# A change to a kernel

A Trainium2 kernel in raw Bass. Each change is traced through the code before it is run; then its result is given, and at the end why.

## The inputs

From the reference program:

~~~python
kernel_name = 'mk_adaln_d1_jaxref_r8_7fcaa9'
~~~

The reference program's inputs, by name, type and shape:

~~~text
L0_attn_x: float32 [8, 256, 256]
L0_attn_W_qkv: float32 [8192, 256]
L0_attn_W_z: float32 [4096, 256]
L0_attn_W_b: float32 [32, 256]
L0_attn_W_a: float32 [32, 256]
L0_attn_conv_w: float32 [8192, 4]
L0_attn_dt_bias: float32 [32]
L0_attn_A_log: float32 [32]
L0_attn_norm_w: float32 [128]
L0_attn_W_out: float32 [256, 4096]
L0_ffn_w_gate: float32 [256, 1024]
L0_ffn_w_up: float32 [256, 1024]
L0_ffn_w_down: float32 [1024, 256]
L0_c: float32 [8, 256]
L0_wmod: float32 [256, 1536]
~~~

## The kernel

This version passes the check below. Parts that the changes do not touch are left out, as marked.

~~~python
from collections import namedtuple
from contextlib import ExitStack
import concourse.bass as bass
from concourse import mybir
ALU = mybir.AluOpType
ACT = mybir.ActivationFunctionType
AXX = mybir.AxisListType.X
F32 = mybir.dt.float32
F16 = mybir.dt.float16
P = 128
HP = P // 2
B, T, C = 8, 256, 256
# ... lines 13 to 16 left out
CK = C // P
BG = 2
NB = B // BG
CH = T // P
TL = BG * CH
TOK = BG * T
U = TL * PV
NT = B * CH
STEPS = NK * NB
LOOP = 2 * NB
LEVELS = (2, 4, 8, 16, 32, 64)
NL = len(LEVELS)
# ... lines 29 to 38 left out
W_SCALE = 64.0
Y_SCALE = P ** 0.5 / (2.0 * W_SCALE * W_SCALE)
# ... lines 41 to 44 left out
def adaln_deltanet_ffn(nc, x, wh, nw, wba, dtb, alog, wgate, wup, wdown, cT, wmod, out):
    with ExitStack() as ctx:
        def sb(name, shape, dt=F32):
            return ctx.enter_context(nc.sbuf_tensor(name, shape, dt))
        S = {}
        def sig(name):
            if name not in S:
                S[name] = ctx.enter_context(nc.semaphore(name))
            return S[name]
        def need(eng, name, count):
            if count <= 0:
                return
            eng.wait_ge(sig(name), count)
        bank = [ctx.enter_context(nc.psum_tensor(f"bank{i}", [P, 512], F32)) for i in range(8)]
# ... lines 59 to 72 left out
        y_acc = sb("y_acc", [P, NT, C])
# ... lines 74 to 81 left out
        kn = sb("kn", [P, 2, TL, P])
# ... lines 83 to 90 left out
        at, e_raw = ae[:, 0], ae[:, 1]
        lt, gt = at[:, 0], at[:, 1]
        e_b = sb("e_b", [P, U, P + 1])
        b_le = sb("b_le", [P, U, P])
        pt = sb("pt", [P, 2, U, P])
# ... lines 96 to 114 left out
        def flat(ap):
            return ap.rearrange("p u s -> p (u s)")
# ... lines 117 to 123 left out
        setup_pt = pt[:].rearrange("p r u s -> p (r u s)")
        wmod_late = flat(e_raw)
        def wmod_cols(kk, i):
            if kk == 0:
                return setup_pt[:, i * C:i * C + C]
            return setup_pt[:, (6 + i) * C:(7 + i) * C] if i < 2 else wmod_late[:, (i - 2) * C:(i - 1) * C]
        small = b_le[:].rearrange("p u s -> p (u s)")
        wba_sb = small[:, 0:CK * 2 * NV].rearrange("p (k h) -> p k h", k=CK)
# ... lines 132 to 134 left out
        cT_sb = small[:, 256:256 + CK * B].rearrange("p (k b) -> p k b", k=CK)
        c_th = small[:, 272:272 + CK * B].rearrange("p (k b) -> p k b", k=CK)
        silu_c = f_small[:, 0:CK * B].rearrange("p (k b) -> p k b", k=CK)
# ... lines 138 to 141 left out
        gate_raw, g_abs = (flat(tt[0:B])[:, i * 2 * C:i * 2 * C + 2 * C].rearrange("p (h c) -> p h c", h=2) for i in range(2))
        gate_rows, g_sign = (flat(go[0:B])[:, i * 2 * C:i * 2 * C + 2 * C].rearrange("p (h c) -> p h c", h=2) for i in range(2))
# ... lines 144 to 146 left out
        log_coarse, log_fine = (sol[:, i].rearrange("p (b h t v) -> p b t h v", b=NB, t=TL, v=PV) for i in (1, 2))
        rank_parts = inv[:].rearrange("p r u s -> p (r u s)").rearrange("p (b k s) -> p b k s", b=NB, k=RANK)
        rank_store = nc.dram_tensor("rank_store", (P, NB, RANK, P), F16, kind="Internal").ap()
        def rank_rows(r, side):
            return (moving, standing)[side][HP:HP + 2 * RANK, r].rearrange("p u s -> p (u s)")
        gate_store = nc.dram_tensor("gate_store", (B, 2 * C), F32, kind="Internal").ap()
        wg_raw = w_raw[:, 0:WCOLS]
        cc_flat = cc[:].rearrange("p i t -> p (i t)")
        wu_raw = cc_flat
        wd_sb = ae[:].rearrange("p i u s -> p (i u s)").rearrange("p (f c) -> p f c", c=C)
        wg_parts = [w16[:, 0, a].rearrange("p (k n) -> p k n", k=CK) for a in range(2)]
        wu_flat = [moving[:].rearrange("p r u s -> p (r u s)"), yl[:, 0:2].rearrange("p l u s -> p (l u s)")]
# ... lines 159 to 165 stand in the diff
        f_gate = flat(b_le[:])
        f_h = [flat(e_b[:])[:, 0:1024], kn[:].rearrange("p r t s -> p (r t s)")]
        f_s = [o[:].rearrange("p t v d -> p (t v d)"), flat(osq[:]), flat(zth[:]), flat(zg[:])]
        f_adj, f_part, f_keep = (yl[:, i].rearrange("p u s -> p (u s)").rearrange("p (i n) -> p i n", i=PLANES)
                                 for i in (2, 3, 4))
        f_two = flat(yl[:, 5])[:, 0:512].rearrange("p (i n) -> p i n", i=2)
        yo = [sol[:, 4][:, 0:C], sol[:, 4][:, C:2 * C]]
# ... lines 173 to 176 left out
        x_t = x.rearrange("(n t p) c -> n p t c", p=P, t=TL)
# ... lines 178 to 180 left out
        def head(s):
            return s.hp * 2 + s.i // NB
        def blk(s):
            return s.i % NB
        def par(s):
            return (s.i // NB) % 2
# ... lines 187 to 193 left out
        def over_tiles(ap):
            return ap.unsqueeze(1).unsqueeze(1).broadcast_to([P, TL, PV, P])
# ... lines 196 to 225 left out
        def _(sp):
            sp.dma_start(cT_sb, cT).then_inc(sig("x_dma_0"), 16)
            sp.dma_start(x_in[0], x_t[0]).then_inc(sig("x_dma_0"), 16)
            sp.dma_start(setup_pt[:, 0:2 * C], wmod[:, 0, 0:2 * C]).then_inc(sig("cond_dma"), 16)
            sp.dma_start(setup_pt[:, 6 * C:8 * C], wmod[:, 1, 0:2 * C]).then_inc(sig("cond_dma"), 16)
            sp.dma_start(x_in[1], x_t[1]).then_inc(sig("x_dma_1"), 16)
            sp.dma_start(w_raw[:, 0:ZCOL], wh[0][:, 0:ZCOL]).then_inc(sig("w_dma"), 16)
            for b in range(2, NB):
                sp.dma_start(x_in[b], x_t[b]).then_inc(sig(f"x_dma_{b}"), 16)
# ... lines 235 to 239 left out
            sp.dma_start(setup_pt[:, 2 * C:6 * C], wmod[:, 0, 2 * C:]).then_inc(sig("setup_dma"), 16)
            sp.dma_start(wmod_late, wmod[:, 1, 2 * C:]).then_inc(sig("setup_dma"), 16)
# ... lines 242 to 250 left out
            def load_rank(n):
                need(sp, "e_ps", (n - 1) * 2)
                hp_, b_ = n // NB, n % NB
# ... lines 254 to 260 left out
            sp.dma_start(gate_store, gate_rows.rearrange("p h c -> p (h c)")).then_inc(sig("gate_dma"), 16)
            for n in range(2, STEPS):
                load_rank(n)
                if n % NB == 0 and n // NB + 1 < NK:
                    load_weights(n // NB + 1, n // NB + 1)
            sp.wait_ge(sig("w_lo"), NK * 4)
            sp.wait_ge(sig("wc"), NK)
# ... lines 268 to 277 stand in the diff
            sp.wait_ge(sig("ql"), STEPS)
# ... lines 279 to 285 stand in the diff
            sp.wait_ge(sig("ah"), STEPS)
            sp.wait_ge(sig("eb"), STEPS)
# ... lines 288 to 302 stand in the diff
                sp.wait_ge(sig(f"out_dma_{i}"), NT // 2 * 16)
        @block.gpsimd
        def _(pool):
# ... lines 306 to 343 left out
            def layernorm_rstd(b):
                ts = slice(b * TL, b * TL + TL)
                pool.wait_ge(sig("ln_aggr"), (b + 1) * TL)
                gp.tensor_tensor(ve[:, ts], mv[:, ts, 1], eps[:, 0:TL], ALU.add).then_inc(sig("ln_eps"), 1)
# ... lines 348 to 356 left out
            gp.memset(e_b[:], 0.0).then_inc(cst, 1)
# ... lines 358 to 389 left out
            def scaled_low(s):
                n = N(s)
                need(pool, "ush", n + 1)
                gp.tensor_tensor(us16[:, 1], us, us16[:, 0], ALU.subtract).then_inc(sig("usl"), 1)
# ... lines 394 to 407 left out
            def decay_beta(s):
# ... lines 409 to 413 left out
                gp.tensor_tensor(e_b[:, :, 1:P + 1], e_raw, b_le[:], ALU.mult).then_inc(sig("eb"), 1)
            def gate_output(s):
                n = N(s)
                need(pool, "zg", n * 2 + 2)
                need(pool, "oo", n + 1)
                need(pool, "o0", n + 1)
                need(pool, "oss", n + 1)
                gp.tensor_tensor(flat(osq[:]), o[:].rearrange("p t v d -> p (t v d)"), flat(zg[:]),
                                 ALU.mult).then_inc(sig("zo"), 1)
            def low_half(s):
# ... lines 424 to 426 left out
                gp.tensor_tensor(a_lo[:, ring(s)], at, a_hi[:], ALU.subtract).then_inc(sig("al"), 1)
            def output_scale(s):
                n = N(s)
                need(pool, "oss", n + 1)
                need(pool, "osc", n * 2)
                need(pool, "n2m", n + 1)
                gp.tensor_tensor(osc[:, 0], oss[:], n2m[:, blk(s), 1].unsqueeze(2).broadcast_to([P, TL, PV]),
                                 ALU.add).then_inc(sig("osc"), 1)
                need(pool, "osc", n * 2 + 1)
                need(pool, "go", n)
                gp.tensor_tensor(osc[:, 1].rearrange("p t v -> p (t v)"), osc[:, 0].rearrange("p t v -> p (t v)"),
                                 mhalf[:, 0:U], ALU.pow).then_inc(sig("osc"), 1)
            def scaled_output(s):
                n = N(s)
                need(pool, "osc", n * 2 + 2)
                need(pool, "zo", n + 1)
                need(pool, "gt_ps", n * 2)
                if n == 0:
                    pool.wait_ge(sig("gate_dma"), 32)
                gp.tensor_tensor(go[:], osq[:],
                                 osc[:, 1].rearrange("p t v -> p (t v)").unsqueeze(2).broadcast_to([P, U, P]),
                                 ALU.mult).then_inc(sig("go"), 1)
            def unit_system(s):
                n = N(s)
                need(pool, "at", n + 1)
                need(pool, "h_ps", (n - 1) * 2)
                gp.affine_select(out=a1[:, ring(s)], in_=at, compare_op=ALU.not_equal, fill=1.0, base=0,
                                 pattern=[[0, U], [1, P]], channel_multiplier=-1).then_inc(sig("a1"), 1)
            def first_inverse(s):
                n = N(s)
                need(pool, "a1", n + 1)
                need(pool, "tm_ps", (n - 1) * 2)
                gp.tensor_tensor(invT[:, ring(s)], maskT1[:].unsqueeze(1).broadcast_to([P, U, P]), a1[:, ring(s)],
                                 ALU.mult).then_inc(sig("it"), 1)
# ... lines 461 to 467 stand in the diff
                r_ = slice(j % 8, j % 8 + 1)
                gp.tensor_tensor(f_ve[:, r_], f_mv[:, j % 8, 1:2], eps[:, 0:1], ALU.add).then_inc(sig("ln_eps"), 1)
                pool.wait_ge(sig("ln_eps"), NB + j + 1)
                gp.tensor_tensor(f_rstd[:, r_], f_ve[:, r_], mhalf[:, 0:1], ALU.pow).then_inc(sig("ln_rstd"), 1)
            def hidden_low(j):
                b, ts = j // TL, slice(j % TL * P, j % TL * P + P)
                pool.wait_ge(sig("f_hi"), j + 1)
                gp.tensor_tensor(h16[:, 1, :, b, ts], h_f[:, j % 4], h16[:, 0, :, b, ts], ALU.subtract).then_inc(sig("f_lo"), 1)
            def add_residual(j):
                pool.wait_ge(sig("yo_mul"), j + 1)
                gp.tensor_tensor(yo[j % 2], yo[j % 2], y_acc[:, j], ALU.add).then_inc(sig("yo_ready"), 1)
            def body(s0, s1, s2, s3):
                if s3:
                    gate_output(s3)
# ... lines 482 to 487 stand in the diff
                    low_half(s1)
                if s2:
                    scaled_low(s2)
                if s0:
                    queries_low(s0)
                if s3:
                    scaled_output(s3)
                if s0:
                    split_weights(s0)
                    if N(s0) > 0:
                        key_norm(s0)
                    masked_beta(s0)
# ... lines 500 to 522 stand in the diff
            all_steps(pool, body, last_bodies)
            for u in range(UNITS):
                if u >= 3:
                    add_residual(u - 3)
                if 0 < u < NT - 3:
                    hidden_low(u + 3)
                if u + 5 < NT:
                    add_input(u + 5)
# ... lines 531 to 534 left out
        def _(pe):
# ... lines 536 to 540 left out
            def modulation_columns(dst, kinds):
                for k in range(CK):
                    for i_, i in enumerate(kinds):
                        for kk in range(CK):
                            ins = m(dst[:, (k * 2 + i_) * B:(k * 2 + i_ + 1) * B], wmod_cols(kk, i)[:, k * P:k * P + P],
                                    silu_c[:, kk, :], start=(kk == 0), stop=(kk == CK - 1))
# ... lines 547 to 549 left out
            modulation_columns(bank[7][:, 288:320], (0, 1))
            def turn_input(b):
# ... lines 552 to 554 left out
                for k in range(CK):
                    need(pe, "hT", ((b - 2) * CK + k + 1) * BG)
                    for t in range(TL):
                        ins = tr(bank[b % 2 * 2 + k][:, t * P:t * P + P], xn[b % 2][:, t, k * P:k * P + P], ident[:])
                    ins.then_inc(sig("xnT_ps"), 1)
            def gate_products(b):
                pe.wait_ge(sig("hT"), (b + 1) * CK * BG)
# ... lines 562 to 570 left out
            m(bank[7][:, 256:256 + 2 * NV], ones[0:1, :], rows).then_inc(sig("rows_ps"), 1)
            pe.wait_ge(sig("rows_upper"), NL)
# ... lines 573 to 590 left out
            pe.wait_ge(sig("hT"), NB * CK * BG)
            def rank_sums():
                pe.wait_ge(sig("g_log"), 3 + 2 * NB)
# ... lines 594 to 599 left out
            def decay_sums():
# ... lines 601 to 605 left out
                m(bank[7][:], gt[:], gl).then_inc(sig("cum_ps"), 1)
# ... lines 607 to 612 left out
            def project(i, s):
# ... lines 614 to 617 left out
                split_product(bP[i % 2][:],
                              [[weights(s, a, c * QCOLS + i * P, c * QCOLS + i * P + P) for a in range(2)] for c in range(CK)],
                              [[h16[:, a, c, blk(s), :] for a in range(2)] for c in range(CK)]).then_inc(sig("proj_ps"), 1)
# ... lines 621 to 627 left out
            def z_rows(h, s):
# ... lines 629 to 634 left out
                ins.then_inc(sig("z_ps"), 1)
# ... lines 636 to 659 left out
            def turn_normed(s):
# ... lines 661 to 663 left out
                ins.then_inc(sig("knt_ps"), 1)
# ... lines 665 to 830 left out
            def body(s0, s1, s2, s3):
# ... lines 832 to 884 left out
                if s0:
                    need(pe, "vv", N(s0) * 2)
# ... lines 887 to 910 left out
                if s2:
                    second_output(s2)
                if s1:
# ... lines 914 to 919 stand in the diff
                    level_left(4, s1)
                    level_right(4, s1)
                if s3:
# ... lines 923 to 927 left out
                    key_query(s0)
                    key_key(s0)
                if s1:
# ... lines 931 to 945 stand in the diff
                for k in range(CK):
                    c_ = (j % 2) * C + k * P
                    ins = tr(bk[:, c_:c_ + P], xn_f[:, j % 8, k * P:k * P + P], ident[:])
                ins.then_inc(sig("f_xnT_ps"), 1)
            def expand(bk, parts, u):
                b, q, hh = u // TL, u // 2, u % 2
                ts = slice(q % BG * T, q % BG * T + T)
                for p_ in range(PLANES):
                    cols_ = slice(p_ * C + hh * P, p_ * C + hh * P + P)
                    ins = split_product(bk[p_ // 2][:, (p_ % 2) * T:(p_ % 2) * T + T],
                                        [[parts[a][:, k, cols_] for a in range(2)] for k in range(CK)],
                                        [[h16[:, a, k, b, ts] for a in range(2)] for k in range(CK)])
                    if p_ % 2:
                        yield ins
            def gate(u):
# ... lines 961 to 969 stand in the diff
                need(pe, "f_silu", (u - 1) * 2)
                for ins in expand(bank[2 + u % 2 * 2:4 + u % 2 * 2], wg_parts, u):
                    ins.then_inc(sig("gate_ps"), 1)
# ... lines 973 to 979 stand in the diff
            def down_part(j, hh, first, last):
                bk = bank[j % 2] if j >= NT - 4 else bank[0]
                u = j // 2 * 2 + hh
# ... lines 983 to 988 left out
                for p_ in range(PLANES):
                    ins = m(bk[:, (j % 2) * C:(j % 2) * C + C], s_[:, p_, j % 2 * P:j % 2 * P + P], wd_sb[:, 2 * p_ + hh, :],
# ... lines 991 to 996 left out
            def last_bodies(s0, s1, s2, s3):
                if not s2:
                    gate(1)
# ... lines 1000 to 1027 stand in the diff
                if 0 < u and u + 1 < UNITS:
                    gate(u + 1)
                    up(u + 1)
                if 0 < u < NT - 3:
                    turn_hidden(u + 3)
# ... lines 1033 to 1038 left out
        def _(act):
# ... lines 1040 to 1056 left out
            for b in range(NB):
                for k in range(CK):
                    act.wait_ge(sig("xnT_ps"), b * CK + k + 1)
                    for g in range(BG):
                        s_ = b * BG + g
                        A(hT[:, b, k, g * T:g * T + T], bank[b % 2 * 2 + k][:, g * T:g * T + T], ACT.Identity,
                          scale=modT[:, k * 6 + 1, s_:s_ + 1], bias=modT[:, k * 6, s_:s_ + 1]).then_inc(sig("hT"), 1)
                act.wait_ge(sig("hT"), (b + 1) * CK * BG)
# ... lines 1065 to 1072 left out
            A(expA, bank[7][:, 256 + NV:256 + 2 * NV], ACT.Exp).then_inc(sig("rows_ready"), 1)
            A(dtb_b, bank[7][:, 256:256 + NV], ACT.Copy).then_inc(sig("rows_ready"), 1)
# ... lines 1075 to 1079 left out
            def rank_high():
                for i in range(2):
                    act.wait_ge(sig("cum_ps"), i + 1)
                    A(rank_parts[:, :, 2 * i], bank[4 + i][:].rearrange("p (b s) -> p b s", s=P), ACT.Copy).then_inc(sig("logs_read"), 1)
            def level_start():
                act.wait_ge(sig("same_ps"), 1)
                for u in range(U):
                    A(yl[:, :, u], ident16[:].unsqueeze(1).broadcast_to([P, NL, P]), ACT.Copy).then_inc(sig("yl_ready"), 1)
            def gates_kept():
                act.wait_ge(sig("mod_ps"), 1)
                A(gate_raw, bank[4][0:B, :].rearrange("p (h c) -> p h c", h=2), ACT.Copy).then_inc(sig("mod_copied"), 1)
# ... lines 1091 to 1129 left out
            def keys_normed(s):
# ... lines 1131 to 1134 left out
                for t in range(TL):
                    A(kn[:, ring(s), t], bB[0][:, t * P:t * P + P], ACT.Copy, scale=rn[:, t:t + 1]).then_inc(sig("kn"), 1)
# ... lines 1137 to 1147 left out
            def cross_kept(s):
# ... lines 1149 to 1152 left out
                A(kx16[:, ring(s), 0].rearrange("p g i s -> p (g i) s"), grid(bB[1]), ACT.Copy,
                  scale=1.0 / KQ_SCALE).then_inc(sig("kx"), 1)
            def values_turned(p_, s):
# ... lines 1156 to 1159 left out
                A(v[:, ring(s), :, p_], grid(bB[p_]), ACT.Copy).then_inc(sig("vv"), 1)
# ... lines 1161 to 1165 left out
            def high_half(s):
# ... lines 1167 to 1169 left out
                A(a_hi[:], at, ACT.Copy).then_inc(sig("ah"), 1)
            def inverse_odds(s):
# ... lines 1172 to 1175 left out
                A(odds(inv[:, ring(s)]), ident16[:].rearrange("p (b h) -> p b h", h=2)[:, :, 1].unsqueeze(1)
                  .broadcast_to([P, U, HP]), ACT.Copy).then_inc(sig("io"), 1)
            def inverse_left(l, s):
                need(act, "left_ps", N(s) * NL + l + 1)
                A(lefts(inv[:, ring(s)], l), halves(bL[0], l), ACT.Copy).then_inc(sig("x_ready"), 1)
            def inverse_right(l, s):
                need(act, "right_ps", N(s) * NL + l + 1)
                need(act, "left_ps", N(s) * NL + l + 1)
                A(rights(invT[:, ring(s)], l), halves(bL[1], l), ACT.Copy).then_inc(sig("xt_ready"), 1)
            def level_rows_last(s):
# ... lines 1186 to 1189 left out
                A(yl[HP:P, YL, :, 0:HP], bL[0][HP:P, :].rearrange("p (u s) -> p u s", s=HP), ACT.Copy,
                  scale=-1.0).then_inc(sig("yt"), 1)
# ... lines 1192 to 1220 left out
            def first_output(s):
# ... lines 1222 to 1224 left out
                A(o[:].rearrange("p (g c) v d -> p g c (v d)", c=CH)[:, :, 0, :],
                  bS[0][:].rearrange("p (g n) -> p g n", g=BG), ACT.Copy).then_inc(sig("o0"), 1)
# ... lines 1227 to 1247 left out
            def z_tanh(h, s):
                n = N(s)
                need(act, "z_ps", n * 2 + h + 1)
# ... lines 1251 to 1258 left out
            def gate_weights_high():
                act.wait_ge(sig("w_dma"), (NK + 1) * 16)
                need(act, "y_ps", (STEPS - NB) * 2)
                need(act, "z_ps", (STEPS - NB) * 2)
# ... lines 1263 to 1265 left out
            def up_weights_high(lo, hi):
                act.wait_ge(sig("wu_dma"), 16)
                need(act, "e_ps", STEPS * 2)
                for q in range(lo, hi):
                    qs_ = slice(q * 512, q * 512 + 512)
                    A(wu_flat[0][:, qs_], wu_raw[:, qs_], ACT.Copy, scale=W_SCALE).then_inc(sig("w_hi"), 1)
            def hidden_turned(j):
                b, g, ts = j // TL, j // CH, slice(j % TL * P, j % TL * P + P)
                act.wait_ge(sig("f_xnT_ps"), j + 1 if j >= TL else (j // 2 + 1) * 2)
                need(act, "f_lo", j - 3)
# ... lines 1276 to 1283 stand in the diff
                      bias=modT[:, k * 6 + 3, g:g + 1]).then_inc(sig("f_hT"), 1)
                act.wait_ge(sig("f_hT"), (j + 1) * CK)
                A(h16[:, 0, :, b, ts], h_f[:, j % 4], ACT.Copy).then_inc(sig("f_hi"), 1)
            def gate_silu(u):
                if u == 0:
                    act.wait_ge(sig("f_w_lo"), 8)
                    act.wait_ge(sig("eb"), STEPS)
                need(act, "f_h", u * 2)
                for hf in range(2):
                    act.wait_ge(sig("gate_ps"), u * 2 + hf + 1)
                    A(f_gate[:, hf * 512:hf * 512 + 512], bank[2 + u % 2 * 2 + hf][:], ACT.Silu,
                      scale=1.0 / W_SCALE).then_inc(sig("f_silu"), 1)
# ... lines 1296 to 1299 left out
            def body(s0, s1, s2, s3):
# ... lines 1301 to 1364 left out
                        level_start()
                    keys_normed(s0)
                if s2:
# ... lines 1368 to 1373 stand in the diff
                    inverse_left(4, s1)
                    inverse_right(4, s1)
                    level_rows_last(s1)
# ... lines 1377 to 1380 left out
                    z_tanh(1, s1)
                if s0:
                    high_half(s0)
# ... lines 1384 to 1409 stand in the diff
            for u in range(UNITS):
                if u + 1 < UNITS:
                    gate_silu(u + 1)
                if 0 < u < NT - 3:
                    hidden_turned(u + 3)
# ... lines 1415 to 1417 left out
        def _(dve):
            V = nc.vector
            def silu_condition():
                dve.wait_ge(sig("silu_c"), 1)
                V.tensor_scalar(c_th, c_th, 1.0, 0.5, ALU.add, ALU.mult).then_inc(sig("silu_c"), 1)
# ... lines 1423 to 1431 left out
            def layernorm(b):
                dve.wait_ge(sig("ln_rstd"), b + 1)
                need(dve, "xnT_ps", (b - 1) * CK)
# ... lines 1435 to 1438 left out
            def modulation(part, src):
                modT_k = modT[:].rearrange("p (k m) b -> p k m b", m=6)
                dve.wait_ge(sig("modT_ps"), part + 1)
                V.tensor_copy(modT_k[:, :, 3 * part:3 * part + 2],
                              src.rearrange("p (k i b) -> p k i b", k=CK, i=2)).then_inc(sig("modT_copied"), 1)
                dve.wait_ge(sig("modT_copied"), part + 1)
                plus = modT_k[:, :, 3 * part + 1]
                V.tensor_scalar(plus, plus, 1.0, None, ALU.add).then_inc(sig("modT_ready"), 1)
            def level_masks():
                dve.wait_ge(sig("same_ps"), 1)
                dve.wait_ge(sig("same_ends"), 2)
                V.tensor_copy(same[:, 1:5].rearrange("p l s -> p (l s)"), bank[6][:]).then_inc(sig("same_ready"), 1)
                V.tensor_copy(same[:, 5:7].rearrange("p l s -> p (l s)"), bank[7][:, 0:2 * P]).then_inc(sig("same_ready"), 1)
                dve.wait_ge(sig("same_ready"), 2)
                V.tensor_tensor(mask[:], same[:, 0:7], same[:, 1:8], ALU.subtract).then_inc(sig("mask_steps"), 1)
            def level_masks_diagonal():
                dve.wait_ge(sig("mask_steps"), 3)
                V.tensor_tensor(mask[:], mask[:], ident16[:].unsqueeze(1).broadcast_to([P, 7, P]), ALU.add).then_inc(sig("mask_done"), 1)
# ... lines 1457 to 1460 left out
            def guard_gates():
# ... lines 1462 to 1465 left out
                V.tensor_scalar(g_sign, g_sign, -1.0, None, ALU.add).then_inc(sig("gate_rows"), 1)
# ... lines 1467 to 1470 left out
            def decay_columns():
                dve.wait_ge(sig("ba_ps"), NB)
                for i in range(2):
                    V.tensor_copy(ba[:, 8 * i:8 * i + 8], bank[4 + i][:].rearrange("p (t h) -> p t h", h=2 * NV)).then_inc(sig("ba_done"), 1)
# ... lines 1475 to 1477 left out
                V.tensor_tensor(av, av, dtb_b.unsqueeze(1).broadcast_to([P, NT, NV]), ALU.add).then_inc(sig("ba_done"), 1)
# ... lines 1479 to 1481 left out
            def decay_logs():
                dve.wait_ge(sig("ba_exp"), 2)
                V.tensor_scalar(ba_one, ba_one, 1.0, None, ALU.add).then_inc(sig("ba_done"), 1)
                dve.wait_ge(sig("ba_done"), 5)
                dve.wait_ge(sig("ba_exp"), 3)
                V.tensor_tensor(ba_dt, ba_dt, ba_neg, ALU.add).then_inc(sig("ba_done"), 1)
# ... lines 1488 to 1493 left out
                V.tensor_scalar(log_part, glog, LOG_GRID, None, ALU.add).then_inc(sig("g_log"), 1)
                dve.wait_ge(sig("g_log"), 3)
                five = lambda ap: ap.rearrange("p (b t) (h v) -> p b t h v", t=TL, v=PV)
                for b in range(NB):
                    V.tensor_scalar(log_coarse[:, b], five(log_part)[:, b], -LOG_GRID, None,
                                    ALU.add).then_inc(sig("g_log"), 1)
                dve.wait_ge(sig("g_log"), 3 + NB)
# ... lines 1501 to 1531 left out
            def convolve(i, j, s):
# ... lines 1533 to 1539 left out
                V.scalar_tensor_tensor(dst, src, wc[:, par(s), i, 3 - j:4 - j], dst, ALU.mult,
                                       ALU.add).then_inc(sig(f"conv{i}"), 1)
            def squared_norms(i, s):
                n = N(s)
                need(dve, f"sq{i}", n + 1)
                V.tensor_reduce(n2[:, blk(s), i], sq[:, i], AXX, ALU.add).then_inc(sig("n2"), 1)
# ... lines 1546 to 1557 left out
            def cross_low(s):
                need(dve, "kx", N(s) + 1)
                V.scalar_tensor_tensor(kx16[:, ring(s), 1].rearrange("p g i s -> p (g i) s"), grid(bB[1]), 1.0 / KQ_SCALE,
                                       kx16[:, ring(s), 0].rearrange("p g i s -> p (g i) s"), ALU.mult,
                                       ALU.subtract).then_inc(sig("kxl"), 1)
            def decayed_keys(s):
# ... lines 1564 to 1568 left out
                V.tensor_tensor(at.rearrange("p (t v) s -> p t v s", v=PV),
                                e_b[:, :, 0:P].rearrange("p (t v) s -> p t v s", v=PV),
                                grid(bB[0]).unsqueeze(2).broadcast_to([P, TL, PV, P]), ALU.mult).then_inc(sig("at"), 1)
            def decayed_queries(s):
# ... lines 1573 to 1576 left out
                V.tensor_tensor(pt[:, ring(s)].rearrange("p (t v) s -> p t v s", v=PV),
                                e_b[:, :, 1:P + 1].rearrange("p (t v) s -> p t v s", v=PV),
                                grid(bB[1]).unsqueeze(2).broadcast_to([P, TL, PV, P]), ALU.mult).then_inc(sig("pt"), 1)
            def first_inverse(s):
# ... lines 1581 to 1583 left out
                V.tensor_tensor(evens(inv[:, ring(s)]), bB[0][:].rearrange("p (u b) -> p u b", u=U),
                                mask[:, 0].rearrange("p (b h) -> p b h", h=2)[:, :, 0].unsqueeze(1).broadcast_to([P, U, HP]),
                                ALU.mult).then_inc(sig("iv"), 1)
# ... lines 1587 to 1604 left out
            def second_rest(s):
                n = N(s)
                need(dve, "ks_ps", n + 1)
                if n == 0:
                    dve.wait_ge(sig("cols_ready"), COLS_READY)
                need(dve, "u1_ps", n)
                for g in range(BG):
                    for p_ in range(PV):
                        c_, t = (g * PV + p_) * P, 2 * g + 1
                        V.scalar_tensor_tensor(rr[:, c_:c_ + P], bS[1][:, c_:c_ + P],
                                               col(NEGP, s, t, p_), v[:, ring(s), t, p_],
                                               ALU.mult, ALU.add).then_inc(sig("rr"), 1)
            def second_output(s):
# ... lines 1618 to 1622 left out
                V.tensor_tensor(o[:].rearrange("p (g c) v d -> p g c (v d)", c=CH)[:, :, 1, :],
                                bS[0][:].rearrange("p (g n) -> p g n", g=BG), qs.rearrange("p (g n) -> p g n", g=BG),
                                ALU.add).then_inc(sig("oo"), 1)
            def output_sums(s):
                n = N(s)
                need(dve, "osq", n + 1)
                need(dve, "osc", (n - 1) * 2 + 1)
                V.tensor_reduce(oss[:].rearrange("p t v -> p (t v)"), osq[:], AXX, ALU.add).then_inc(sig("oss"), 1)
            def z_gate(h, s):
# ... lines 1632 to 1634 left out
                V.scalar_tensor_tensor(zg[:, 2 * h:2 * h + 2].rearrange("p t d -> p (t d)"),
                                       zth[:, 2 * h:2 * h + 2].rearrange("p t d -> p (t d)"), 1.0, bP[h][:],
                                       ALU.add, ALU.mult).then_inc(sig("zg"), 1)
            def output_low(h, s):
                n = N(s)
                need(dve, "gh", n * 2 + h + 1)
                V.scalar_tensor_tensor(goT16[:, 1, 4 * h:4 * h + 4], grid(bP[h]), nw_sb[:, 0:1],
                                       goT16[:, 0, 4 * h:4 * h + 4], ALU.mult, ALU.subtract).then_inc(sig("gw"), 1)
            def add_output(h, s):
                n = N(s)
                need(dve, "y_ps", n * 2 + h + 1)
                dst = y_acc[:, blk(s) * TL + 2 * h:blk(s) * TL + 2 * h + 2].rearrange("p t c -> p (t c)")
                if head(s) == 0:
                    V.tensor_copy(dst, bP[h][:]).then_inc(sig("ya"), 1)
                else:
                    need(dve, "ya", (n - NB) * 2 + h + 1)
                    V.tensor_tensor(dst, dst, bP[h][:], ALU.add).then_inc(sig("ya"), 1)
            def gate_weights_low(q):
                dve.wait_ge(sig("w_hi"), NK * 8 + q + 1)
                qs_ = slice(q * 512, q * 512 + 512)
                V.scalar_tensor_tensor(w16[:, 0, 1, qs_], wg_raw[:, qs_], W_SCALE, w16[:, 0, 0, qs_], ALU.mult,
                                       ALU.subtract).then_inc(sig("f_w_lo"), 1)
            def up_weights_low(q):
                dve.wait_ge(sig("w_hi"), NK * 8 + 4 + q + 1)
                need(dve, "left_ps", STEPS * NL)
                need(dve, "right_ps", STEPS * NL)
                qs_ = slice(q * 512, q * 512 + 512)
                V.scalar_tensor_tensor(wu_flat[1][:, qs_], wu_raw[:, qs_], W_SCALE, wu_flat[0][:, qs_], ALU.mult,
# ... lines 1663 to 1670 stand in the diff
                need(dve, "ln_rstd", NB + j - 7 if j > 7 else 0)
                V.bn_stats(f_stats[:, j % 8], y_acc[:, j]).then_inc(sig("ln_stats"), 1)
                dve.wait_ge(sig("ln_stats"), NT + j + 1)
                V.bn_aggr(f_mv[:, j % 8], f_stats[:, j % 8]).then_inc(sig("ln_aggr"), 1)
            def hidden_normed(j):
                dve.wait_ge(sig("ln_rstd"), NB + j + 1)
                if j == 0:
                    dve.wait_ge(sig("f_w_lo"), 4)
                need(dve, "f_xnT_ps", j - 7)
                V.tensor_scalar(xn_f[:, j % 8], y_acc[:, j], f_mv[:, j % 8, 0:1], f_rstd[:, j % 8:j % 8 + 1],
                                ALU.subtract, ALU.mult).then_inc(sig("xn"), 1)
            def hidden_product(u):
                need(dve, "f_abs", u - 1)
                need(dve, "f_s", u - 1)
                if u == 1:
                    dve.wait_ge(sig("knt_ps"), STEPS)
                for hf in range(2):
                    hs = slice(hf * 512, hf * 512 + 512)
                    dve.wait_ge(sig("f_silu"), u * 2 + hf + 1)
                    dve.wait_ge(sig("up_ps"), u * 2 + hf + 1)
                    V.tensor_tensor(f_h[u % 2][:, hs], f_gate[:, hs], bank[6 + hf][:], ALU.mult).then_inc(sig("f_h"), 1)
# ... lines 1692 to 1698 left out
            def count(u):
                dve.wait_ge(sig("f_adj"), u * 3 + 3)
                V.scalar_tensor_tensor(f_part[:, 0:2], f_adj[:, 1:3], -1.0, f_two, ALU.add,
                                       ALU.add).then_inc(sig("f_part"), 1)
# ... lines 1703 to 1717 left out
            def gate_down(j):
# ... lines 1719 to 1721 left out
                bk = bank[j % 2] if j >= NT - 4 else bank[0]
                V.tensor_tensor(yo[j % 2], bk[:, (j % 2) * C:(j % 2) * C + C], gates_f[:, j // CH],
                                ALU.mult).then_inc(sig("yo_mul"), 1)
            def body(s0, s1, s2, s3):
# ... lines 1726 to 1733 left out
                if s0:
# ... lines 1735 to 1738 left out
                    convolve(1, 1, s0)
                    convolve(1, 2, s0)
                    convolve(1, 3, s0)
                    if N(s0) == 0:
# ... lines 1743 to 1748 stand in the diff
                    convolve(2, 3, s0)
                    convolve(3, 1, s0)
                if s1:
# ... lines 1752 to 1757 stand in the diff
                if s3:
                    output_low(0, s3)
                if s0:
                    convolve(3, 3, s0)
                    if N(s0) == 0:
                        step_columns()
# ... lines 1764 to 1771 stand in the diff
                if s3:
                    output_low(1, s3)
# ... lines 1774 to 1786 stand in the diff
                        modulation(1, bank[5][:, 0:32])
                        guard_gates()
                        dve.wait_ge(sig("mask_done"), 2)
# ... lines 1790 to 1793 left out
                    decayed_queries(s0)
                    decayed_keys(s0)
                if s1:
# ... lines 1797 to 1823 stand in the diff
                    second_output(s2)
                    output_sums(s2)
# ... lines 1826 to 1831 stand in the diff
                    gate_down(u - 3)
                if u + 5 < NT:
                    gated(u + 5)
# ... lines 1835 to 1837 left out
                if u + 4 < NT:
                    hidden_normed(u + 4)
                if u + 1 < UNITS:
                    hidden_product(u + 1)
                count(u)
                if u + 5 < NT:
                    hidden_stats(u + 5)
# ... lines 1845 to 1847 left out
_OUT = (B, T, C)
def kernel(**inputs):
# ... lines 1850 to 1860 left out
    for h in range(NK):
        vs = slice(h * PV * P, (h + 1) * PV * P)
        q, k, vv = wq[h * P:(h + 1) * P], wq[qd + h * P:qd + (h + 1) * P], wq[2 * qd:][vs]
        cv = cw[2 * qd:][vs]
        taps = [cw[qd + h * P:qd + (h + 1) * P], cw[h * P:(h + 1) * P], cv[:P], cv[P:]]
        heads.append(np.concatenate([rows128(np.concatenate([k, q, vv], 0).T).reshape(P, -1),
# ... lines 1867 to 1889 left out
~~~

## The check

Each version is built for the chip and then run in the instruction-level simulator with its race detector on. The run must end, and the outputs must be finite and agree with the reference within bounds. A version can fail by a data race, a semaphore race, a deadlock, NaN or inf, wrong values, a read of memory that it has not written, or a refusal by the build. The simulator fills memory that was never written with NaN and refuses most reads of bytes that still belong to an earlier tile.

## Change 1, to the kernel above

~~~diff
--- before.py
+++ after.py
@@ -159,7 +159,9 @@
         wu_parts = [w_.rearrange("p (k n) -> p k n", k=CK) for w_ in wu_flat]
         gates_a = pt[:].rearrange("p r u s -> p (r u s)").rearrange("p (g c) -> p g c", c=C)
         gates_f = sol[:, 0:4].rearrange("p i n -> p (i n)").rearrange("p (g c) -> p g c", c=C)
-        x_f = [v[:, i].rearrange("p t v d -> p (t v d)").rearrange("p (t c) -> p t c", c=C) for i in range(2)]
+        x_v = [v[:, i].rearrange("p t v d -> p (t v d)").rearrange("p (t c) -> p t c", c=C) for i in range(2)]
+        x_f = [flat(e_b[:])[:, 0:1024].rearrange("p (t c) -> p t c", c=C), x_v[0], x_v[1], x_v[0]]
+        gates_0 = kn[:].rearrange("p r t s -> p (r t s)")[:, 0:BG * C].rearrange("p (g c) -> p g c", c=C)
         xn_f = w_raw[:, 0:WCOLS].rearrange("p (t c) -> p t c", c=C)
         h_f = sq[:].rearrange("p r t s -> p (r t s)").rearrange("p (t k s) -> p t k s", k=CK, s=P)
         f_rank_in = cc_flat[:, 0:1024]
@@ -268,10 +270,15 @@
             sp.dma_start(wg_raw, wgate.rearrange("p k n -> p (k n)")).then_inc(sig("w_dma"), 16)
             sp.wait_ge(sig("gate_dma"), 32)
             def load_inputs(b):
-                sp.dma_start(x_f[b % 2], x_t[b]).then_inc(sig(f"f_x_{b % 2}"), 16)
+                sp.dma_start(x_f[b], x_t[b]).then_inc(sig(f"f_x_{b % 2}"), 16)
             def load_gates(dst, kind, half):
                 rows_ = gate_store[4 * half:4 * half + 4, kind * C:kind * C + C]
                 return sp.dma_start(dst[:, 4 * half:4 * half + 4], rows_.unsqueeze(0).broadcast_to([P, 4, C]))
+            sp.wait_ge(sig("knt_ps"), STEPS)
+            sp.dma_start(gates_0, gate_store[0:BG, 0:C].unsqueeze(0).broadcast_to([P, BG, C])).then_inc(sig("f_g0"), 16)
+            sp.wait_ge(sig("at"), STEPS)
+            sp.wait_ge(sig("pt"), STEPS)
+            load_inputs(0)
             sp.wait_ge(sig("vt_ps"), STEPS * 2)
             sp.wait_ge(sig("kq_ps"), STEPS)
             sp.wait_ge(sig("qh"), STEPS)
@@ -279,7 +286,7 @@
             sp.dma_start(wu_raw, wup.rearrange("p k n -> p (k n)")).then_inc(sig("wu_dma"), 16)
             sp.wait_ge(sig("rr"), (STEPS - 1) * 4)
             sp.wait_ge(sig("u0_ps"), STEPS - 1)
-            load_inputs(0)
+            load_inputs(1)
             sp.wait_ge(sig("o1_ps"), STEPS - 1)
             load_gates(gates_a, 0, 0).then_inc(sig("f_ga"), 16)
             sp.wait_ge(sig("al"), STEPS)
@@ -288,15 +295,15 @@
             sp.dma_start(wd_sb, wdown).then_inc(sig("wd_dma"), 16)
             sp.wait_ge(sig("rr"), STEPS * 4)
             sp.wait_ge(sig("u0_ps"), STEPS)
-            load_inputs(1)
+            load_inputs(2)
             sp.wait_ge(sig("o1_ps"), STEPS)
-            load_gates(gates_a, 0, 1).then_inc(sig("f_ga"), 16)
+            load_gates(gates_a, 0, 1).then_inc(sig("f_gb"), 16)
             for half in range(2):
                 load_gates(gates_f, 1, half).then_inc(sig("f_gf"), 16)
             for j in range(NT):
-                if j % TL == 0 and j // TL + 2 < NB:
-                    need(sp, "x2_ready", j + TL)
-                    load_inputs(j // TL + 2)
+                if j == 0:
+                    sp.wait_ge(sig("x2_ready"), 2 * TL)
+                    load_inputs(3)
                 sp.wait_ge(sig("yo_ready"), j + 1)
                 sp.dma_start(out_t[j], yo[j % 2]).then_inc(sig(f"out_dma_{j % 2}"), 16)
             for i in range(2):
@@ -461,7 +468,7 @@
             def add_input(j):
                 pool.wait_ge(sig("x2_mul"), j + 1)
                 pool.wait_ge(sig(f"f_x_{j // TL % 2}"), (j // TL // 2 + 1) * 16)
-                gp.tensor_tensor(y_acc[:, j], y_acc[:, j], x_f[j // TL % 2][:, j % TL], ALU.add).then_inc(sig("x2_ready"), 1)
+                gp.tensor_tensor(y_acc[:, j], y_acc[:, j], x_f[j // TL][:, j % TL], ALU.add).then_inc(sig("x2_ready"), 1)
             def hidden_rstd(j):
                 pool.wait_ge(sig("ln_aggr"), NT + j + 1)
                 need(pool, "xn", NT + j - 7 if j > 7 else 0)
@@ -482,6 +489,9 @@
                 if s1:
                     unit_system(s1)
                     first_inverse(s1)
+                    if not s0:
+                        for j in range(TL):
+                            add_input(j)
                 if s3:
                     output_scale(s3)
                 if s1:
@@ -500,23 +510,20 @@
                     if N(s0) == 0:
                         key_norm(s0)
                     decay_beta(s0)
-            def last_bodies(s0, s1, s2, s3):
-                gate_output(s3)
-                if s2:
-                    for j in range(TL):
-                        add_input(j)
-                if not s2:
-                    hidden_low(2)
-                    hidden_low(3)
-                output_scale(s3)
-                if s2:
-                    scaled_low(s2)
-                scaled_output(s3)
-                if s2:
+                if s1 and not s0:
                     for j in range(TL):
                         hidden_rstd(j)
                     hidden_low(0)
                     hidden_low(1)
+            def last_bodies(s0, s1, s2, s3):
+                gate_output(s3)
+                if s2:
+                    scaled_low(s2)
+                output_scale(s3)
+                scaled_output(s3)
+                if s2:
+                    hidden_low(2)
+                    hidden_low(3)
                 if not s2:
                     add_input(TL)
                     hidden_rstd(TL)
@@ -914,6 +921,9 @@
                     level_rows(4, s1)
                     bank_z(0, s0, s3)
                     z_rows(0, s1)
+                    if not s0:
+                        turn_hidden(0)
+                        turn_hidden(1)
                 if s0:
                     turn_normed(s0)
                 if s1:
@@ -931,15 +941,21 @@
                     level_left(5, s1)
                     bank_z(1, s0, s3)
                     z_rows(1, s1)
+                    if not s0:
+                        turn_hidden(2)
+                        turn_hidden(3)
                     residue(s1)
                     level_right(5, s1)
             def turn_hidden(j):
                 pe.wait_ge(sig("xn"), NT + j + 1)
-                bk = bank[7 - j // 2] if j < TL else bank[1]
+                bk = bank[2 + j // 2] if j < TL else bank[1]
                 if j < TL:
-                    pe.wait_ge(sig("x_ready"), STEPS * NL)
-                    pe.wait_ge(sig("xt_ready"), STEPS * NL)
-                    pe.wait_ge(sig("yt"), STEPS)
+                    pe.wait_ge(sig("iv"), STEPS)
+                    pe.wait_ge(sig("pt"), STEPS)
+                    pe.wait_ge(sig("at"), STEPS)
+                    pe.wait_ge(sig("vv"), STEPS * 2)
+                    pe.wait_ge(sig("kx"), STEPS)
+                    pe.wait_ge(sig("kxl"), STEPS)
                 else:
                     pe.wait_ge(sig("ya"), STEPS * 2)
                     need(pe, "f_hT", j * CK)
@@ -961,9 +977,7 @@
                 pe.wait_ge(sig("f_lo"), (u // 2 + 1) * 2)
                 pe.wait_ge(sig("f_w_lo"), 4)
                 if u == 0:
-                    pe.wait_ge(sig("iv"), STEPS)
-                    pe.wait_ge(sig("pt"), STEPS)
-                    pe.wait_ge(sig("vv"), STEPS * 2)
+                    pe.wait_ge(sig("f_hT"), TL * CK)
                 elif u == 1:
                     pe.wait_ge(sig("oo"), STEPS)
                     pe.wait_ge(sig("u1"), STEPS)
@@ -973,7 +987,9 @@
             def up(u):
                 if u == 0:
                     pe.wait_ge(sig("f_w_lo"), 8)
-                    pe.wait_ge(sig("f_hT"), TL * CK)
+                    pe.wait_ge(sig("x_ready"), STEPS * NL)
+                    pe.wait_ge(sig("xt_ready"), STEPS * NL)
+                    pe.wait_ge(sig("yt"), STEPS)
                 need(pe, "f_h", u * 2)
                 for ins in expand(bank[6:8], wu_parts, u):
                     ins.then_inc(sig("up_ps"), 1)
@@ -1000,28 +1016,23 @@
                 if s2:
                     refine(s2)
                     first_values(s2)
+                    gate(0)
                     key_state(s2)
                     first_output(s2)
-                    turn_hidden(0)
-                    turn_hidden(1)
                 bank_turn_output(0, s0, s3)
                 turn_output(0, s3)
                 if s2:
                     query_state(s2)
                     second_values(s2)
-                    turn_hidden(2)
-                    turn_hidden(3)
+                    up(0)
                 bank_turn_output(1, s0, s3)
                 turn_output(1, s3)
                 bank_output(0, s0)
                 project_output(0, s3)
                 if s2:
                     second_output(s2)
-                    gate(0)
                 bank_output(1, s0)
                 project_output(1, s3)
-                if s2:
-                    up(0)
             all_steps(pe, body, last_bodies)
             up(1)
             for u in range(UNITS):
@@ -1276,8 +1287,9 @@
                 if j == 0:
                     act.wait_ge(sig("modT_ready"), 2)
                     act.wait_ge(sig("n2"), STEPS * 2)
-                    act.wait_ge(sig("z_ps"), STEPS * 2)
-                bk = bank[7 - j // 2] if j < TL else bank[1]
+                if j % TL == 0:
+                    act.wait_ge(sig("z_ps"), (STEPS - NB + b + 1) * 2)
+                bk = bank[2 + j // 2] if j < TL else bank[1]
                 for k in range(CK):
                     c_ = (j % 2) * C + k * P
                     A(h_f[:, j % 4, k], bk[:, c_:c_ + P], ACT.Identity, scale=modT[:, k * 6 + 4, g:g + 1],
@@ -1368,6 +1380,9 @@
                     output_squares(s2)
                 if s1:
                     z_tanh(0, s1)
+                    if not s0:
+                        hidden_turned(0)
+                        hidden_turned(1)
                 if s0:
                     keys_turned(s0)
                 if s1:
@@ -1384,26 +1399,24 @@
                 if s1:
                     inverse_right(5, s1)
             def last_bodies(s0, s1, s2, s3):
-                if not s2:
-                    gate_silu(0)
-                if s2:
-                    up_weights_high(0, 2)
+                if s2:
+                    hidden_turned(2)
                     refined(s2)
-                    up_weights_high(2, 4)
+                    hidden_turned(3)
                     first_scaled(s2)
                     scaled_high(s2)
                     first_kept(s2)
+                    up_weights_high(0, 2)
                     first_output(s2)
-                    hidden_turned(0)
-                    hidden_turned(1)
+                    up_weights_high(2, 4)
                 output_high(0, s3)
+                if s2:
+                    gate_silu(0)
                 if s2:
                     query_part(s2)
                 output_high(1, s3)
                 if s2:
                     second_kept(s2)
-                    hidden_turned(2)
-                    hidden_turned(3)
                     output_squares(s2)
             all_steps(act, body, last_bodies)
             magnitude(0)
@@ -1663,8 +1676,12 @@
                                        ALU.subtract).then_inc(sig("f_w_lo"), 1)
             def gated(j):
                 dve.wait_ge(sig("ya"), (STEPS - NB + j // TL + 1) * 2)
-                dve.wait_ge(sig("f_ga"), (j // 8 + 1) * 16)
-                V.scalar_tensor_tensor(y_acc[:, j], y_acc[:, j], Y_SCALE, gates_a[:, j // CH], ALU.mult,
+                if j < TL:
+                    dve.wait_ge(sig("f_g0"), 16)
+                else:
+                    dve.wait_ge(sig("f_gb" if j // 8 else "f_ga"), 16)
+                gates_j = gates_0[:, j // CH] if j < TL else gates_a[:, j // CH]
+                V.scalar_tensor_tensor(y_acc[:, j], y_acc[:, j], Y_SCALE, gates_j, ALU.mult,
                                        ALU.mult).then_inc(sig("x2_mul"), 1)
             def hidden_stats(j):
                 dve.wait_ge(sig("x2_ready"), j + 1)
@@ -1743,6 +1760,11 @@
                         rank_low()
                 if s1:
                     level_rows(1, s1)
+                    if not s0:
+                        for j in range(TL):
+                            gated(j)
+                        gate_weights_low(0)
+                        gate_weights_low(1)
                 if s0:
                     convolve(2, 1, s0)
                     convolve(2, 2, s0)
@@ -1752,6 +1774,9 @@
                     level_rows(2, s1)
                 if s2:
                     second_rest(s2)
+                    if not s0:
+                        gate_weights_low(2)
+                        gate_weights_low(3)
                 if s0:
                     convolve(3, 2, s0)
                     squared_norms(0, s0)
@@ -1764,8 +1789,8 @@
                 if s1:
                     level_rows(3, s1)
                     if not s0:
-                        gate_weights_low(0)
-                        gate_weights_low(1)
+                        hidden_stats(0)
+                        hidden_stats(1)
                 if s0:
                     squared_norms(1, s0)
                     guarded_norms(s0)
@@ -1774,13 +1799,18 @@
                     add_output(0, s3)
                 if s2:
                     second_output(s2)
+                    if not s0:
+                        hidden_normed(0)
+                        hidden_normed(1)
+                        hidden_stats(2)
+                        hidden_stats(3)
                 if s1:
                     level_rows(4, s1)
+                if s2:
+                    output_sums(s2)
                     if not s0:
-                        gate_weights_low(2)
-                        gate_weights_low(3)
-                if s2:
-                    output_sums(s2)
+                        hidden_normed(2)
+                        hidden_normed(3)
                 if s0:
                     if N(s0) == 0:
                         level_masks_diagonal()
@@ -1797,27 +1827,19 @@
                     z_gate(0, s1)
                     correction(s1)
                     z_gate(1, s1)
-                    if not s0:
-                        for j in range(TL):
-                            gated(j)
                 if s0:
                     first_inverse(s0)
             def last_bodies(s0, s1, s2, s3):
                 if s2:
-                    for j in range(TL):
-                        hidden_stats(j)
-                    for j in range(TL):
-                        hidden_normed(j)
                     up_weights_low(0)
                     up_weights_low(1)
+                    second_rest(s2)
                 if not s2:
                     hidden_stats(TL)
-                    hidden_product(0)
-                if s2:
-                    second_rest(s2)
+                output_low(0, s3)
+                if s2:
                     up_weights_low(2)
                     up_weights_low(3)
-                output_low(0, s3)
                 output_low(1, s3)
                 add_output(0, s3)
                 if s2:
@@ -1826,6 +1848,7 @@
                 add_output(1, s3)
                 if s2:
                     gated(TL)
+                    hidden_product(0)
             all_steps(dve, body, last_bodies)
             for u in range(UNITS):
                 if u >= 3:
~~~

### Trace

1. Hunks in order.
- Views: x_f becomes four entries (e_b[0:1024], v slot 0, v slot 1, v slot 0); gates_0 is the first 512 columns of kn.
- SP: gates_0 on new "f_g0"; load_inputs(0) moves up into e_b, and loads 1, 2, 3 shift; the second half of gates_a goes on new "f_gb".
- Pool: add_input(0..3), hidden_rstd(0..3) and hidden_low(0..1) move into the tail body; hidden_low(2..3) moves to the first last body.
- PE: turn_hidden(0..3) moves into the tail body, on banks 2 and 3; gate(0) and up(0) move earlier; waits are redistributed.
- ACT: hidden_turned, up_weights_high and gate_silu(0) move; the z_ps wait becomes one per block.
- DVE: gated, gate_weights_low, hidden_stats, hidden_normed and hidden_product(0) move earlier; gated picks gates_0 for j < 4.

2. Sizes: NB=4, TL=4, NT=16, BG=2, C=256, P=128. With `U = TL * PV` and PV=2, U=8. e_b has 8*129=1032 columns, so `[:, 0:1024]` fits as 4x256. kn has 2*4*128=1024, and gates_0 takes 512. The new branches test "not s0" together with s1 or s2. They run in the tail body, where s1=L=STEPS-1, s2=L-1 and s3=L-2.

3. Is kn free for gates_0? SP executes `sp.wait_ge(sig("knt_ps"), STEPS)`, the transposes that read kn, the last of which PE ran in the preceding body. The gate_store contents are covered by the earlier `gate_dma` wait of 32. gated(0) waits for f_g0 at 16, the only DMA on that semaphore. hidden_product(1), which writes f_h[1]=kn, follows gated on the same engine, and hidden_stats(0..3) has by then waited on x2_ready. The x2_ready increments follow the x2_mul completions, so the reads have ended.

4. Is e_b free for x block 0? Its printed readers are decayed_keys and decayed_queries; SP waits at and pt at STEPS, and pool's last write precedes them through "eb". The next writer, hidden_product(0), follows hidden_stats(3), which waited x2_ready >= 4, so pool's four reads of e_b have completed.

5. Two DMAs share f_x_0 (blocks 0 and 2), and the Trainium skill warns that two DMAs in flight on one semaphore can fill a count early. Block 2 is issued after rr reaches STEPS*4. The last second_rest is in DVE's last body, after hidden_stats(0) waited x2_ready, which needs add_input(0), which waited f_x_0 >= 16. So DMA 0 has ended first. Block 3 waits x2_ready >= 8; add_input(4) had waited f_x_1 >= 16. The same wait protects v slot 0, shared by blocks 1 and 3. Targets are 16, 16, 32, 32 for j=0, 4, 8, 12, as required.

6. Can that x2_ready wait stall SP? At u=2 pool runs add_input(7). Store 0 needs add_residual(0) at u=3, and add_input(12) is at u=7. No cycle. gates_a readers take f_ga for j=4..7 and f_gb for j=8..15, one semaphore per half, matching the two loads; each half has a single 16.

7. gated(0..3): `ya >= (STEPS-3)*2` is step STEPS-4, s3 of the preceding body, so DVE has already issued it and y_acc block 0 is final. Next, gate_weights_low(0) waits w_hi from gate_weights_high. Its guards, y_ps and z_ps at (STEPS-NB)*2, are met before the tail. Its call site on ACT is left out: if it sat behind inverse_left(2), DVE would wait before level_rows(2). The printed lines do not show that, and it stays a residual risk.

8. Tail chain: DVE gated(0..3), then pool add_input(0..3), then DVE hidden_stats(0,1), then pool hidden_rstd(0,1), then hidden_normed(0,1), then hidden_stats(2,3), hidden_rstd(2,3), hidden_normed(2,3). Pool reaches hidden_rstd after scaled_output(s3) and scaled_low(s2), whose inputs come from earlier work. The interleaving stats 2 after normed 1 is compatible with pool's order 0,1,2,3, because normed(1) needs only rstd(1). No cycle.

9. hidden_normed writes w_raw, which holds raw gate weights. `dve.wait_ge(sig("f_w_lo"), 4)` follows all four low passes, and each low pass waited for its ACT high pass. Closed.

10. PE stands in turn_hidden(0) before level_left(4). DVE must reach hidden_normed(1) before that: it first runs add_output(0,s3) and second_output(s2). PE has issued second_output(s2) ahead. project_output(0,s3) lies in left-out lines; between z_rows(0) and level_left(4) no s3 call is printed, and old DVE code already put add_output(0,s3) before level_rows(4). That order places it earlier. turn_hidden(2,3) waits for hidden_normed(2,3), behind level_rows(4) and output_sums(s2). PE's level_rows(4) is issued already, and ACT runs output_squares(s2) before z_tanh(0). Closed.

11. Banks 2 and 3: new waits name iv, pt, at, vv, kx and kxl at their final counts, matching the printed bB reads other than that of `keys_normed`, which comes earlier on ACT. Does residue(s1), issued after turn_hidden(3), use these banks? Its definition is left out; nothing printed puts it there. ACT waits f_xnT_ps at 2 for j=0,1 and at 4 for j=2,3, so neither bank is read while PE writes its other half. gate(0) waits f_hT at TL*CK=8, all ACT reads of both banks.

12. hidden_turned(0) overwrites h16 block 0. `(STEPS - NB + b + 1) * 2` with b=0 is the z product of the last step on block 0; the projections were earlier on PE, whose matmuls complete in program order per the Trainium skill. For j=4, 8, 12 the target rises by 2, ending at STEPS*2. h_f reuses sq, guarded by n2 at STEPS*2.

13. First last body. ACT: hidden_turned(2), refined, hidden_turned(3), up to first_kept, up_weights_high(0,2). DVE's up_weights_low(0) waits for those, then second_rest needs key_state, behind gate(0). gate(0) needs f_lo 2 (pool, tail end), f_w_lo 4 and f_hT 8; ACT delivers the latter after refined, before any need of key_state. Then turn_output(0), output_high(0), output_low(0), low(2), low(3) give f_w_lo 8. gate_silu(0) and up(0) wait on that, and neither blocks it: up_weights_high(2,4) and output_high(0) precede gate_silu(0), and turn_output(0) precedes up(0). hidden_product(0) follows with f_silu 2 and up_ps 2. Banks 6 and 7 wait on x_ready, xt_ready and yt at the last count.

14. Second last body: hidden_stats(4) waits add_input(4), behind scaled_output(L), whose DVE inputs came in the previous body. gate(1) uses h16 tiles 0 and 1, f_lo 2. Closed.

15. Weighing: no fault is met in the printed lines. The riskiest new access is the DMA of x into e_b while the tail runs, closed by the waits on at and pt at STEPS. What remains open is unseen: where gate_weights_high is called, residue's banks, and what f_stats and f_mv alias. The forecast is that it passes; if not, a deadlock around gate_weights_low or a race on bank 2 or 3 would be likeliest.

Verdict before the run: it passes the check (chance of passing: 73 in 100).

### Result

The version passed the check. It also gave the right result on a Trainium2 chip.

## Why change 1 passed

A near version failed with a semaphore race:

~~~text
SemaphoreRace: DVE (I-49247) waits for semaphore $130 f_ga >= 16, which can be met by SP (I-326) (incremented it to 16) and also by SP (I-335) (incremented it to 32): on hardware the wait may pass after either.
~~~

From that version to this one:

~~~diff
--- before.py
+++ after.py
@@ -298,5 +298,5 @@
             load_inputs(2)
             sp.wait_ge(sig("o1_ps"), STEPS)
-            load_gates(gates_a, 0, 1).then_inc(sig("f_ga"), 16)
+            load_gates(gates_a, 0, 1).then_inc(sig("f_gb"), 16)
             for half in range(2):
                 load_gates(gates_f, 1, half).then_inc(sig("f_gf"), 16)
@@ -1680,5 +1680,5 @@
                     dve.wait_ge(sig("f_g0"), 16)
                 else:
-                    dve.wait_ge(sig("f_ga"), (j // 8 + 1) * 16)
+                    dve.wait_ge(sig("f_gb" if j // 8 else "f_ga"), 16)
                 gates_j = gates_0[:, j // CH] if j < TL else gates_a[:, j // CH]
                 V.scalar_tensor_tensor(y_acc[:, j], y_acc[:, j], Y_SCALE, gates_j, ALU.mult,
~~~

The easiest place to break was the pair of loads that fill `gates_a`. In the near version both halves incremented `f_ga`, and `gated` waited `(j // 8 + 1) * 16`. For j = 4 to 7 that is 16. The message says that this wait can be met by SP I-326, which brings the semaphore to 16, and also by SP I-335, which brings it to 32.

Nothing holds SP's second load until the wait at 16 has passed, or until the first load has completed. Before it SP waits on `rr` and `u0_ps` at their full counts and `o1_ps` at STEPS. `gated(TL)` stands near the end of the first last body, after `second_rest(s2)`, so those counts can fill before DVE reaches its wait.

The passing version sends the second half to `f_gb` and waits `"f_gb" if j // 8 else "f_ga"`. Each semaphore then has one DMA and one target of 16. The rule comes from the message. The DMA skill page supports it: with two DMAs in flight on one semaphore, early engine completions of the second can fill the first's count.

In the kernel before the change, the 16 wait was first met by `gated(0)` in the tail body, and `add_input`, `hidden_stats` and `second_rest` followed it before `rr` could complete. That likely ordered it.

The trace in hindsight. The forecast was right. Step 6 decided it: "one semaphore per half, matching the two loads; each half has a single 16", which is the line that separates the near version. Step 5 applied the shared-semaphore rule properly to `f_x_0`. Its "Block 3 waits x2_ready >= 8" agrees with `2 * TL`. Step 12's targets rise by 2 per block and end at STEPS*2, as the code gives.



Step 7 left the call site of `gate_weights_high` open, step 10 rested partly on left-out lines and on the old DVE order, and step 11 left the body of `residue` unseen. The pass settles the doubts over deadlock and over a race on banks 2 and 3 for this build; the right result on the chip agrees.

To carry over. When a change moves the first wait on a semaphore later, and that wait counts the first DMA alone, check whether a second DMA that increments the same semaphore can now be issued before that wait has passed and before the first DMA has completed; if it can, the two loads need separate semaphores, or a wait for the total of both as `gate_down` has on `f_gf`, or the second needs a wait that holds it back, as `load_inputs(3)` has.
